# A change to a kernel

A Trainium2 kernel in raw Bass. Each change is traced through the code before it is run; then its result is given, and at the end why.

## The kernel

This version passes the check below. Parts that the changes do not touch are left out, as marked.

~~~python
from contextlib import ExitStack
import concourse.bass as bass
from concourse import mybir
ALU = mybir.AluOpType
ACT = mybir.ActivationFunctionType
F32 = mybir.dt.float32
I32 = mybir.dt.int32
U32 = mybir.dt.uint32
F16 = mybir.dt.float16
BF16 = mybir.dt.bfloat16
AX = mybir.AxisListType.X
P = 128
# ... lines 13 to 60 left out
def gnn(nc, x, src, dst, edge_attr, W1f, b1f, W2f, b2f, W1b, b1b, W2b, b2b, W1n, b1n, W2n, b2n, out):
    N, D = x.shape
    E = src.shape[0]
    DE = edge_attr.shape[1]
    H = W1f.shape[1]
    CE = P * U
    NCH = -(-E // CE)
    NCH += NCH % 2
    TILES = NCH * U
    PADS = NCH * CE - E
    TAILT, TAILP = divmod(E - (NCH - 1) * CE, P)
    assert 0 < E - (NCH - 1) * CE and TAILP
    WB = 4
    WIN = WB * P
    GB = 16
    SLACK = 12
    BIG = float(1 << 20)
# ... lines 78 to 83 stand in the diff
    SPARE_ROWS = 16
    RING = HALF + SPARE_ROWS
    BITS = 16
    V = 6
    PACK = 512 // V
    PACK_BANKS = -(-CTILES // PACK)
    SCRATCH = 32
    NT = -(-(N + P + PADS) // (P * 8)) * P * 8
    NQ = P * Q
    NN = N // NQ
    TAILN = (N - NN * NQ) // Q
    assert NN % 4 == 0 and TAILN * Q + NN * NQ == N and 0 < TAILN < P
    F = 2 * D + DE
    W0 = D + 1
    ZW = 528
    assert 2 * W0 * (NT // P) % ZW == 0 and ZW >= NT // P // NCH * 2 * D
    def dram(name, shape, dt):
# ... lines 101 to 103 left out
    means = [dram("means1", [NT, D], F32), dram("means2", [NT, D], F32), dram("y_rows", [NT, D], F32)]
# ... lines 105 to 119 left out
    with ExitStack() as ctx:
        scope = [ctx]
        def sb(name, shape, dt=F32):
            return ctx.enter_context(nc.sbuf_tensor(name, shape, dt))
        def sem(name):
            return scope[-1].enter_context(nc.semaphore(name))
        bank = [ctx.enter_context(nc.psum_tensor(f"bank{i}", [P, 512], F32)) for i in range(8)]
        ident = sb("ident", [P, P])
        before = sb("before", [P, U, P])
        trash = sb("trash", [P, 1])
        half = sb("half", [P, U])
        pad_row = sb("pad_row", [1, PADS], I32)
        zeros = sb("zeros", [P, ZW])
        col = [sb("src_col", [P, NCH, U], I32), sb("dst_col", [P, NCH, U], I32)]
        get = [sb("src_get", [P, NCH, U], I32), sb("dst_get", [P, NCH, U], I32)]
        get_row = sb("src_get_row", [P, NCH, U], I32)
        put_row = sb("src_put_row", [P, NCH, U], I32)
        trash_row = sb("trash_row", [P, 1])
        put_dst = sb("put_dst", [P, NCH, U], I32)
        rden = sb("rden", [P, NCH, U])
        eps = sb("eps", [P, 1])
# ... lines 141 to 146 stand in the diff
        b1e = sb("b1e", [2 * H, 1])
        b1nn = sb("b1nn", [2 * H, 1])
        b2e = sb("b2e", [1, 2 * D])
        b2nn = sb("b2nn", [P, Q, D])
        node_sums = sb("node_sums", [P, NBLK + SPAN, D])
        base_row = sb("base_row", [P, TILES], I32)
        hot_at = sb("hot_at", [P, NCH, U])
        steps = sb("steps", [P, WIN], F16)
        flag = sb("flag", [1, 1], I32)
        inactive = sb("inactive", [P, TILES])
        eps0 = sb("eps0", [P, 1])
# ... lines 158 to 164 stand in the diff
        def by_block(t, g, rows):
            return t[0:rows // P * P, :].rearrange("(b p) d -> p b d", p=P)[:, bass.ds(g * GB, GB), :]
        def by_run(t, g):
            return t[bass.ds(g * (GB * P), GB * P), :].rearrange("(p b) d -> p (b d)", p=P)
        def last_group(t, buf, store):
            full, rest = divmod(N - (NG - 1) * GB * P, P)
            at = (NG - 1) * GB * P
            whole = t[at:at + full * P, :].rearrange("(b p) d -> p b d", p=P)
            pairs = [(buf[:, 0:full, :], whole), (buf[0:rest, full:full + 1, :], t[at + full * P:N, :].unsqueeze(1))]
            return [(d, s) for s, d in pairs] if store else pairs
        def window_bases(c, eng):
            return nc.values_load_multi_w_load_instructions(
                base_row[0:1, bass.ds(c * U, U)], engines=[eng.engine], min_val=0, max_val=NBLK,
                skip_runtime_bounds_check_because="a base is an id below NT, over 128")[1]
        def front():
            with ExitStack() as lctx:
                def tmp(name, shape, dt=F32):
                    return lctx.enter_context(nc.sbuf_tensor(name, shape, dt))
                def pair(name, shape, dt=F32):
                    return [tmp(f"{name}{h}", shape, dt) for h in range(2)]
                scratch = node_sums[:, SCRATCH:, :].rearrange("p b d -> p (b d)")
                taken = [0]
                def carve(shape, dt=F32, size=4):
# ... lines 188 to 191 left out
                    assert taken[0] <= (NBLK + SPAN - SCRATCH) * D
# ... lines 193 to 224 left out
                lane_p, slot_no2 = carve([P, 1]), carve([P, TILES])
                lower, ones16, zeros16 = carve([P, P], BF16, 2), carve([P, P], BF16, 2), carve([P, P], BF16, 2)
                win_c, has_c, deg_c, share_c = (carve([P, CTILES]) for _ in range(4))
                neg_lane_no2 = carve([P, 1])
                taken[0] = 0
                chosen = [carve([P, U, WORDS]) for _ in range(2)]
                vals = carve([P, TILES, V], BF16, 2)
                pick = [carve([P, U, CW * P], BF16, 2) for _ in range(2)]
                packed = carve([P, CTILES, V])
                pick_far = [carve([P, CW * P]) for _ in range(2)]
                assert taken[0] <= nat_words
                FIRST = 5
                first_ids = tmp("first_ids", [P, FIRST * U], I32)
                into = tmp("into", [P, TILES, WB])
                into_c = tmp("into_c", [P, CTILES, WC])
                lane_at, lane_c_at = tmp("lane_at", [P, TILES]), tmp("lane_c_at", [P, CTILES])
                lane_no, one = tmp("lane_no", [P, P]), tmp("one", [P, 1])
# ... lines 242 to 248 stand in the diff
                             for t in x_in]
                ring = [tmp(f"ring{q}", [P, U, D]) for q in range(HALF)]
                ring += [t[:, U * q:U * q + U, :] for t in (*y_out, z, sq) for q in range(GB // U)]
                assert len(ring) == RING
                avg, var, rs, inv = (tmp(n, [P, GB]) for n in ("avg", "var", "rs", "inv"))
                def fsem(name):
                    handle = nc.alloc_semaphore(name="front_" + name)
                    front_sems.append(handle)
                    return handle
                (consts_ready, loaded, drawn, ids_in, pads_in, pad_written, emptied, halo_in, turned, ids_out, base_in,
                 ich, counted, nat_ready, runs_ready, bad_ready, place_ready, get_ready) = (fsem(n) for n in (
                     "consts_ready", "loaded", "drawn", "ids_in", "pads_in", "pad_written", "emptied", "halo_in",
                     "turned", "ids_out", "base_in", "ids_chain", "counted", "nat_ready", "runs_ready", "bad_ready",
                     "place_ready", "get_ready"))
                (dst_hot_ready, dst_hot_too, marked, table_ready, off_ready, src_hot_ready, src_hot_too, looked, chosen_ready, act_ready, ranked,
                 pick_ready, packed_ready, list_ready, lanes_off) = (
                     fsem(n) for n in (
# ... lines 266 to 283 left out
                def last_group_of(c):
                    return min((2 * U * c + SLACK + SPAN - 1) // GB, NG)
                def stores_of(q):
                    return len(range(q, NG, STORES))
                def group_of(g):
                    return node_sums[:, g * GB:min((g + 1) * GB, NBLK + SPAN), :]
                def tiles_of(k):
                    return CW if k else U
                def landed(n):
# ... lines 293 to 295 left out
                    return gathered[q], 16 * (sum(tiles_of(j) * whole for j in range(k)) + tiles_of(k) * (c // GATHERS + 1))
                def added_by(k, chunks):
                    return chunks + (k - 1) * NCH + U * NCH if k else U * chunks
                def early(c):
                    return ring[c // 2][:, CW * (c % 2):CW * (c % 2) + CW, :]
# ... lines 301 to 308 left out
                with nc.Block() as block:
                    @block.gpsimd
                    def _(pool):
# ... lines 312 to 326 left out
                        numbers(steps[:, :], [[1, WIN]])
# ... lines 328 to 338 left out
                        for n in range(NCH):
# ... lines 340 to 346 left out
                            for u in range(U):
                                pool.indirect_dma_start(
                                    ring[n % RING][:, u, :], None, x,
                                    bass.IndirectOffsetOnAxis((get[SRC][:, n, u:u + 1] if n >= FIRST else
                                                               first_ids[:, n * U + u:n * U + u + 1]).bitcast(U32), 0)
                                ).then_inc(gathered[n % GATHERS], 16)
                        pool.wait_ge(list_ready, 1)
                        pool.wait_ge(spread_ready, NCH)
                        for n in range(NCH, 3 * NCH):
                            k, c = divmod(n, NCH)
                            if c == 0:
                                for j in range(STORES):
                                    pool.wait_ge(stored[j], 16 * k * stores_of(j))
                            if c >= GATHERS:
                                pool.wait_ge(*landed(n - GATHERS))
                            if k == 2 and c >= LATE:
                                pool.wait_ge(spread_ready, n - LATE + 1)
# ... lines 364 to 371 stand in the diff
                        v = nc.vector
                        count = [0]
                        def step(ins):
                            count[0] += 1
                            ins.then_inc(ich, 1)
                            dve.wait_ge(ich, count[0])
                        v.memset(near[:, 0:HALO], -1).then_inc(emptied, 1)
                        v.memset(near[:, CE + HALO:], -1).then_inc(emptied, 1)
                        v.memset(zeros[:, :], 0.0)
                        for t in (w1e, w2e, w1n, w2n):
                            v.memset(t[:, :], 0.0).then_inc(emptied, 1)
# ... lines 383 to 388 stand in the diff
                        v.memset(zeros16, 0.0)
                        step(v.memset(ones_col, 1.0))
                        dve.wait_ge(ids_in, 16 * 4)
                        dve.wait_ge(pads_in, 32)
                        for k in (SRC, DST):
                            v.tensor_scalar(nat_f[k], nat[k], 0.0, None, ALU.add).then_inc(nat_ready, 1)
                        firsts = nat[DST].rearrange("q (a j) -> q a j", a=U)[:, :, 0:1]
                        assert P == 1 << 7
                        step(v.tensor_scalar(base_nat.unsqueeze(2), firsts, 7, None, ALU.arith_shift_right))
                        dve.wait_ge(consts_ready, 3)
                        step(v.scalar_tensor_tensor(out=base_near, in0=due, scalar=float(-SLACK), in1=base_nat,
                                                    op0=ALU.add, op1=ALU.max))
                        v.scalar_tensor_tensor(out=base_ok, in0=due, scalar=float(SLACK), in1=base_near,
                                               op0=ALU.add, op1=ALU.min).then_inc(nat_ready, 1)
                        for k in (SRC, DST):
                            dve.wait_ge(turned, k + 1)
                            for a in range(U):
# ... lines 406 to 443 left out
                        def rows_of(out, ids):
                            assert P == 128 and GB == 16
                            at = tuple(slice(0, m) for m in out.shape)
                            lo7, lo11, part = (t[at] for t in (blocks, groups, row_part))
                            step(v.tensor_scalar(lo7, ids, 7, None, ALU.arith_shift_right))
                            step(v.tensor_scalar(lo11, ids, 11, None, ALU.arith_shift_right))
                            step(v.tensor_scalar(part, ids, float(GB), None, ALU.mult))
                            step(v.scalar_tensor_tensor(out=part, in0=lo7, scalar=float(1 - GB * P), in1=part,
                                                        op0=ALU.mult, op1=ALU.add))
                            step(v.scalar_tensor_tensor(out=out, in0=lo11, scalar=float(GB * P - GB), in1=part,
# ... lines 454 to 471 left out
                        v.tensor_scalar(place, hot_at[:, :, :], -1.0, float(WIN), ALU.max, ALU.min).then_inc(place_ready, 1)
# ... lines 473 to 567 left out
                        for c in range(NCH):
                            h = c % 2
                            hold(dve, packed_ready, c - 1)
                            for u in range(U - (h == 0)):
                                w = P if u == 0 else CW * P
# ... lines 573 to 584 left out
                        step(v.scalar_tensor_tensor(out=has_c, in0=packed[:, :, 2], scalar=float(P), in1=packed[:, :, 1],
                                                    op0=ALU.mult, op1=ALU.add))
                        step(v.scalar_tensor_tensor(out=get_c[:, :], in0=has_c, scalar=float(P), in1=packed[:, :, 0],
                                                    op0=ALU.mult, op1=ALU.add))
                        step(v.tensor_scalar(deg_c, packed[:, :, 5], 1.0, None, ALU.max))
                        v.tensor_scalar(has_c, packed[:, :, 5], 0.0, None, ALU.is_gt)
                        step(v.reciprocal(share_c, deg_c))
                        step(v.tensor_tensor(out=share_c, in0=share_c, in1=has_c, op=ALU.mult))
                        rel_c, near_c = (t.rearrange("p (c j) -> p c j", j=CW) for t in (packed[:, :, 4], win_c))
                        for j in range(CW):
                            ins = v.tensor_scalar(near_c[:, :, j], rel_c[:, :, j], float(-NEXT * j), None, ALU.add)
                        step(ins)
                        for m in range(WC):
                            ins = v.scalar_tensor_tensor(out=into_c[:, :, m], in0=win_c, scalar=float(m), in1=share_c,
                                                         op0=ALU.is_equal, op1=ALU.mult)
                        step(v.tensor_tensor(out=win_c, in0=win_c, in1=has_c, op=ALU.mult))
                        v.tensor_reduce(top[:, 0:1], hot, AX, ALU.max)
# ... lines 602 to 608 stand in the diff
                        dve.wait_ge(counted, 1)
                        v.tensor_scalar(flag[:, :], bank[3][0:1, 0:1], 0.0, None, ALU.is_equal).then_inc(list_ready, 1)
                        def products(n):
                            k, c = divmod(n, NCH)
                            h = n % 2
                            dve.wait_ge(*landed(n))
                            rows = (ring[c % RING][:, :, :], early(c), late[c % LATE][:, :, :])[k]
                            t, w, weights = (CW, WC, into_c) if k else (U, WB, into)
                            hold(dve, summed, n - 1)
                            if k == 0:
                                v.tensor_scalar(lanes[h][:, U - 1, :], steps[:, 0:P], -2.0,
                                                lane_at[:, c * U + U - 1:c * U + U], ALU.mult, ALU.is_equal)
                            v.tensor_tensor(out=spread[h][:, :].rearrange("p (t w d) -> p t w d", t=t, w=w),
                                            in0=rows.unsqueeze(2).broadcast_to([P, t, w, D]),
                                            in1=weights[:, c * t:(c + 1) * t, :].unsqueeze(3).broadcast_to([P, t, w, D]),
                                            op=ALU.mult).then_inc(spread_ready, 1)
                        def adds(n):
                            k, c = divmod(n, NCH)
                            t, w = (1, SPAN) if k else (U, WB)
                            if k == 0:
                                dve.wait_ge(emptied_sums, last_group_of(c) + 1)
                            bases = nc.values_load_multi_w_load_instructions(
                                base_row[0:1, c * U:c * U + t], engines=[nc.vector.engine], min_val=0, max_val=NBLK,
                                skip_runtime_bounds_check_because="a base is bounded in its row")[1]
                            dve.wait_ge(summed, n + 1)
                            for u in range(t):
                                hold(dve, added, added_by(k, c) + u)
                                o = node_sums[:, bass.ds(bases[u], w), :]
# ... lines 637 to 693 left out
                    def _(pe):
# ... lines 695 to 744 left out
                        for c in range(NCH):
# ... lines 746 to 748 left out
                            for j in range(CW):
                                b, t = divmod(c * CW + j, PACK)
                                for u in range(j, U):
                                    ins = nc.tensor.matmul(bank[4 + b][:, t * V:(t + 1) * V],
                                                           pick[c % 2][:, u, j * P:(j + 1) * P], vals[:, c * U + u, :],
                                                           start=(u == j), stop=(u == U - 1))
                            ins.then_inc(packed_ready, 1)
                        pe.wait_ge(bad_ready, 1)
                        nc.tensor.matmul(bank[3][0:1, 0:1], bad, ones_col, start=True, stop=False)
                        nc.tensor.matmul(bank[3][0:1, 0:1], order_any, ones_col[0:NCH, :], start=False, stop=True
                                         ).then_inc(counted, 1)
                        for n in range(3 * NCH):
                            h, k = n % 2, n // NCH
                            t, w = (CW, WC * D) if k else (U, WB * D)
                            pe.wait_ge(lanes_ready, n + 1)
                            pe.wait_ge(spread_ready, n + 1)
                            hold(pe, added, added_by(*divmod(n - 1, NCH)) if n > 1 else 0)
# ... lines 766 to 775 stand in the diff
                                                           spread[h][:, u * w:(u + 1) * w], start=True, stop=True)
                            ins.then_inc(summed, 1)
                    @block.sync
                    def _(sp):
                        whole = (NCH - 1) * CE
                        for k, ids in ((SRC, src), (DST, dst)):
                            sp.dma_start(nat[k][0:NCH - 1, :], ids[0:whole].rearrange("(c e) -> c e", e=CE)
                                         ).then_inc(ids_in, 16)
                            sp.dma_start(nat[k][NCH - 1:NCH, 0:E - whole], ids[whole:E].unsqueeze(0)).then_inc(ids_in, 16)
                        sp.wait_ge(drawn, 1)
                        for k in (SRC, DST):
                            sp.dma_start(nat[k][NCH - 1:NCH, E - whole:], pad_row[:, :]).then_inc(pads_in, 16)
                        sp.wait_ge(ids_in, 64)
                        sp.wait_ge(pads_in, 32)
                        for k in (DST, SRC):
                            sp.dma_start(pad_ids[k].rearrange("(c e) -> c e", c=NCH), nat[k]).then_inc(pad_written, 16)
                        sp.wait_ge(nat_ready, 3)
                        sp.dma_start(base_dram.rearrange("(q a) -> q a", a=U), base_ok).then_inc(ids_out, 16)
# ... lines 794 to 826 left out
                        def load_x(g):
                            hold(sp, blended, g - 1)
                            sp.dma_start(x1_in[g % 2][:, :, :].rearrange("p b d -> p (b d)"), by_run(means[0], g)
# ... lines 830 to 835 left out
                        for k in range(2):
                            for g in range(NG):
# ... lines 838 to 847 left out
                                sp.dma_start(by_run(means[k], g), group_of(g).rearrange("p b d -> p (b d)")
                                             ).then_inc(stored[g % STORES], 16)
                                sp.dma_start(backward[k][bass.ds(g * (GB * P), GB * P), :].rearrange(
                                    "(p r) d -> p (r d)", p=P), zeros[:, 0:GB * D]).then_inc(zeroed, 16)
                        load_x(NG - 1)
                        for g in range(NG):
                            h = g % 2
                            sp.wait_ge(y_ready, g + 1)
                            sp.dma_start(by_run(means[2], g), y_out[h][:, :, :].rearrange("p b d -> p (b d)")
# ... lines 857 to 866 left out
                    def _(act):
# ... lines 868 to 911 left out
                        for c in range(0, NCH, 2):
                            i = c // 2
                            hold(act, pick_too, i - 1)
                            nc.scalar.activation(pick_far[i % 2], steps[:, 0:CW * P], ACT.Square,
# ... lines 916 to 924 left out
                        def lane_hots(n):
                            k, c = divmod(n, NCH)
                            h = n % 2
                            w, t, at = (CW, CW, lane_c_at) if k else (U, U - 1, lane_at)
# ... lines 929 to 935 left out
                            nc.scalar.activation(lanes[h][:, 0:t, :], off[:, 0:t, :], ACT.Relu, bias=one[:, 0:1],
# ... lines 937 to 963 left out
                        nc.scalar.copy(group_of(NG), zeros[:, 0:SPAN * D].rearrange("p (b d) -> p b d", d=D)
# ... lines 965 to 981 left out
        def get_col(k, c):
            return col[k][:, bass.ds(c, 1), :].rearrange("p a u -> p (a u)").unsqueeze(2)
        def layer(k):
# ... lines 985 to 992 left out
            with ExitStack() as lctx:
# ... lines 994 to 1012 left out
                with nc.Block() as block:
                    @block.sync
                    def _(sp):
# ... lines 1016 to 1018 left out
                        def body(c, h, j):
                            hold(sp, same_ready, c - 1)
                            sp.dma_start(rows[h][:, :], row_of[DST][bass.ds(c, 1), :].broadcast_to([P, CE])
                                         ).then_inc(rows_in[h], 16)
                            sp.dma_start(nxt[bass.ds(c * (per * P), per * P), :].rearrange("(p r) d -> p (r d)", p=P),
# ... lines 1024 to 1029 left out
                    def _(dve):
# ... lines 1031 to 1034 left out
                        def stage_get(c, h):
                            nc.vector.tensor_scalar(ix_get[h][:, :], get[SRC][:, bass.ds(c, 1), :].squeeze(1), 0.0,
                                                    None, ALU.add).then_inc(get_ready, 1)
                        def body(c, h, j):
# ... lines 1039 to 1048 left out
                            if k == 0:
# ... lines 1050 to 1053 left out
                                ids = col[DST][:, bass.ds(c, 1), :].squeeze(1)
# ... lines 1055 to 1060 left out
                                chain.step(nc.vector.tensor_scalar(put_dst[:, bass.ds(c, 1), :].squeeze(1), t1[:, :],
                                                                   2.0, None, ALU.mult))
                            else:
# ... lines 1064 to 1067 left out
                                r = rden[:, bass.ds(c, 1), :].squeeze(1)
# ... lines 1069 to 1084 left out
                            nc.vector.tensor_tensor(out=ix_put[h][:, :], in0=put_dst[:, bass.ds(c, 1), :].squeeze(1),
# ... lines 1086 to 1088 left out
                    def _(pool):
                        if k == 0:
                            pool.wait_ge(ones_set, 2)
                        def body(s, h, j, gather=True, scatter=True):
# ... lines 1093 to 1098 left out
                            for u in range(U):
                                if gather:
                                    pool.indirect_dma_start(
                                        got[h][:, u, 0:w_in], None, source,
                                        bass.IndirectOffsetOnAxis(ix_get[h][:, u:u + 1].bitcast(U32), 0)
                                    ).then_inc(gathered[h], 16)
                                if scatter:
                                    pool_hold(pool, scattered[u % 2], 16 * ((U // 2) * (s - 2) + u // 2))
                                    pool.indirect_dma_start(
                                        halves, bass.IndirectOffsetOnAxis(ix_put[h][:, u:u + 1].bitcast(U32), 0),
# ... lines 1109 to 1145 left out
        def node_views(t, width):
            main = t[0:NN * NQ, :].rearrange("(c p q) d -> c p (q d)", p=P, q=Q)
            tail = t[NN * NQ:N, :].rearrange("(p q) d -> p (q d)", q=Q)
            def view(c, parts):
                return tail if parts < P else main[bass.ds(c, 1), :, :].squeeze(0)
# ... lines 1151 to 1238 left out
        def edges_general():
            with ExitStack() as lctx:
# ... lines 1241 to 1258 left out
                with nc.Block() as block:
                    @block.sync
                    def _(sp):
                        def body(c, h, j):
                            hold(sp, same_ready, c - 1)
                            for k in (SRC, DST):
                                sp.dma_start(rows[k][h][:, :], row_of[k][bass.ds(c, 1), :].broadcast_to([P, CE])
# ... lines 1266 to 1271 left out
                            else:
                                sp.dma_start(feat[h][:, :, 2 * D:], attr_main[bass.ds(c, 1), :, :, :].squeeze(0)
# ... lines 1274 to 1276 left out
                    def _(pool):
                        def body(s, h, j, gather=True, scatter=True):
# ... lines 1279 to 1284 left out
                            for u in range(U):
                                for k, at in ((DST, 0), (SRC, D)):
                                    if gather:
                                        pool.indirect_dma_start(
                                            feat[h][:, u, at:at + D], None, y_table,
                                            bass.IndirectOffsetOnAxis(ix_get[k][h][:, u:u + 1].bitcast(U32), 0)
                                        ).then_inc(gathered[h], 16)
                                for k, at in ((DST, 0), (SRC, D)):
                                    if scatter:
                                        pool_hold(pool, scattered[k], 16 * (U * (s - 2) + u))
                                        pool.indirect_dma_start(
                                            flow_rows, bass.IndirectOffsetOnAxis(ix_put[k][h][:, u:u + 1].bitcast(U32), 0),
# ... lines 1297 to 1309 left out
                    def _(dve):
                        chain = Chain(dve, ech, 6)
                        v = nc.vector
                        def stage_get(c, h):
                            for k in (SRC, DST):
                                ins = v.tensor_scalar(ix_get[k][h][:, :], get[k][:, bass.ds(c, 1), :].squeeze(1), 0.0,
                                                      None, ALU.add)
                            ins.then_inc(get_ready, 1)
                        def body(c, h, j):
# ... lines 1319 to 1330 left out
                            ids = col[SRC][:, bass.ds(c, 1), :].squeeze(1)
# ... lines 1332 to 1342 left out
                            v.tensor_scalar(ix_put[DST][h][:, :], put_dst[:, bass.ds(c, 1), :].squeeze(1), 0.0, None,
# ... lines 1344 to 1394 left out
        def set_window(hot, c, u):
            return nc.vector.tensor_scalar(hot[:, u, :], steps[:, :], hot_at[:, bass.ds(c, 1), u:u + 1].squeeze(1),
                                           None, ALU.is_equal)
        def sum_windows(hot, parts, banks, w):
            for u in range(U):
                for m in range(WB):
                    at = ((u % 2) * WB + m) * W0
                    for i, part in enumerate(parts):
                        ins = nc.tensor.matmul(banks[u // 2][:, at:at + w], hot[:, u, m * P:(m + 1) * P],
                                               part[:, u, 0:w], start=(i == 0), stop=(i == len(parts) - 1))
            return ins
        def add_window(added, banks, base, u, w):
            t = node_sums[:, bass.ds(base, WB), 0:w]
            at = (u % 2) * WB * W0
            nc.vector.tensor_tensor(
                out=t, in0=t, in1=banks[u // 2][:, at:at + WB * W0].rearrange("p (m w) -> p m w", w=W0)[:, :, 0:w],
                op=ALU.add).then_inc(added, 1)
        def edges_fast():
            with ExitStack() as lctx:
                def buf(name, shape, dt=F32):
                    return lctx.enter_context(nc.sbuf_tensor(f"h_{name}", shape, dt))
                def pair(name, shape, dt=F32):
                    return [buf(f"{name}{h}", shape, dt) for h in range(2)]
                DS = D + 1
                rows, same = pair("rows", [P, CE], I32), pair("same", [P, U, 2 * P], BF16)
                at, y_win, pick = pair("at", [P, CE], F16), pair("y_win", [P, U, WB, D]), pair("pick", [P, WB, CE], BF16)
                y_hi, y_mid, y_lo = (buf(n, [P, U, WB, D], BF16) for n in ("y_hi", "y_mid", "y_lo"))
                y_rest = buf("y_rest", [P, U, WB, D])
                feat, feat_t, hid = pair("feat", [P, U, F]), pair("feat_t", [P, CE]), pair("hid", [2 * H, CE])
                sums = pair("sums", [P, U, DS])
                hi, mid_, lo = (pair(n, [P, U, 2 * D + 1], BF16) for n in ("hi", "mid", "lo"))
# ... lines 1426 to 1432 stand in the diff
                r0, z0, sq0 = pair("r0", [P, U, D]), buf("z0", [P, U, D]), buf("sq0", [P, U, D])
                avg0, var0, rs0, inv0 = (buf(n, [P, U]) for n in ("avg0", "var0", "rs0", "inv0"))
                away, later, put = (buf(n, [P, U]) for n in ("away", "later", "put"))
                node_of = buf("node_of", [P, WB])
                rank, weight, twice = buf("rank", [P, 1]), buf("weight", [P, 1]), buf("twice", [P, 1])
                ones16 = buf("ones16", [1, P], BF16)
                earlier = buf("earlier", [P, 1], BF16)
                b2_rest = [buf(f"b2_rest{i}", [1, 2 * D]) for i in range(2)]
                b2_part = [buf(f"b2_part{i}", [1, U, 2 * D], BF16) for i in range(3)]
                rows_in, attrs_in, scattered, at_in, y_in = (
                    [sem(f"h_{n}{h}") for h in range(2)]
                    for n in ("rows_in", "attrs_in", "scattered", "at_in", "y_in"))
                gathered = [sem(f"h_gathered{q}") for q in range(AHEAD)]
                r0_in, slot_in = [sem(f"h_r0_in{h}") for h in range(2)], [sem(f"h_slot_in{h}") for h in range(2)]
                z0_ready, sq0_ready, var0_ready, rs0_ready, y0_ready, zch = (sem(f"h_{n}") for n in (
                    "z0_ready", "sq0_ready", "var0_ready", "rs0_ready", "y0_ready", "source_chain"))
                unpack_ready, s_hi_ready, s_rest_ready, s_mid_ready, s_lo_ready = (sem(f"h_{n}") for n in (
# ... lines 1450 to 1466 left out
                with nc.Block() as block:
                    @block.sync
                    def _(sp):
                        def body(c, h, j, q, r):
                            hold(sp, z0_ready, c - 1, alone=True)
                            sp.dma_start(r0[h][:, :, :], rows0[:, bass.ds(c, 1), :].rearrange(
                                "p a (u d) -> p (a u) d", d=D)).then_inc(r0_in[h], 16)
                            hold(sp, pick_ready, c - 1, alone=True)
                            sp.dma_start(at[h][:, :], place_dram[bass.ds(c, 1), :].broadcast_to([P, CE])
# ... lines 1476 to 1478 left out
                            for u in range(U):
                                sp.dma_start(y_win[h][:, u, :, :], y_lanes[:, bass.ds(bases[u], WB), :]
                                             ).then_inc(y_in[h], 16)
                            hold(sp, unpack_ready, c - 1, alone=True)
                            sp.dma_start(slot_at[h][:, :], slot_dram[bass.ds(c, 1), :].broadcast_to([P, CE])
                                         ).then_inc(slot_in[h], 16)
                            hold(sp, turned, c - 1, alone=True)
                            if known(c, lambda c: c == NCH - 1):
                                sp.dma_start(feat[h][:, 0:TAILT, 2 * D:], attr_tail).then_inc(attrs_in[h], 16)
                                sp.dma_start(feat[h][0:TAILP, TAILT:TAILT + 1, 2 * D:], edge_attr[E - TAILP:E, :]
                                             .unsqueeze(1)).then_inc(attrs_in[h], 16)
                            else:
                                sp.dma_start(feat[h][:, :, 2 * D:], attr_main[bass.ds(c, 1), :, :, :].squeeze(0)
                                             ).then_inc(attrs_in[h], 16)
                            hold(sp, same_ready, c - 1, alone=True)
                            sp.dma_start(rows[h][:, :], row_of[SRC][bass.ds(c, 1), :].broadcast_to([P, CE])
                                         ).then_inc(rows_in[h], 16)
                        edges_over(sp, body)
                    @block.gpsimd
                    def _(pool):
                        for n in range(NCH + AHEAD):
                            m = n - AHEAD
                            if n < NCH:
# ... lines 1502 to 1509 stand in the diff
                                pool.wait_ge(sums_ready, m + 1)
                                for u in range(U):
                                    if u % 2 == 0:
                                        hold(pool, scattered[u // 2], 16 * (U // 2) * m)
                                    pool.indirect_dma_start(
                                        backward[u // 2], bass.IndirectOffsetOnAxis(
                                            ix_put[m % 2][:, u:u + 1].bitcast(U32), 0),
                                        sums[m % 2][:, u, 0:D], None, compute_op=ALU.add).then_inc(scattered[u // 2], 16)
                        for half_sem in scattered:
                            pool.wait_ge(half_sem, 16 * U // 2 * NCH)
                    @block.vector
                    def _(dve):
                        chain = Chain(dve, ech, 3)
                        v = nc.vector
                        setup = Chain(dve, set_up, 12)
                        setup.step(v.tensor_scalar(rank[:, :], trash[:, :], float(-N), None, ALU.add))
                        setup.step(v.tensor_scalar(rank[:, :], rank[:, :], -1.1, 70.0, ALU.mult, ALU.add))
                        for j in range(CW):
# ... lines 1528 to 1535 left out
                        for i, t in enumerate((b2e, b2_rest[0])):
# ... lines 1537 to 1547 left out
                        def unpack_hots(c, h, j):
                            hold(dve, slot_in[h], 16 * (j + 1))
                            hold(dve, turned, c - 1)
                            for a in range(CW):
                                ins = v.tensor_scalar(unpack[h][:, a, :], slot_at[h][:, :], slot_of[:, a:a + 1], None,
                                                      ALU.is_equal)
                            ins.then_inc(unpack_ready, 1)
                        def src_rest(c, q):
                            hold(dve, s_hi_ready, c + 1)
                            v.tensor_tensor(out=s_rest[:, :, :], in0=y_src[q][:, :, :], in1=s_parts[0][:, :, :],
# ... lines 1558 to 1574 left out
                        def finish0(c, h):
                            hold(dve, rs0_ready, c + 1)
                            zchain.step(v.reciprocal(inv0[:, :], rs0[:, :]))
                            zchain.step(v.tensor_tensor(out=inv0[:, :], in0=inv0[:, :], in1=inactive[:, bass.ds(c * U, U)],
# ... lines 1579 to 1631 left out
                        def targets(c, h):
                            chain.body(c)
                            ids = put_row[:, bass.ds(c, 1), :].squeeze(1)
# ... lines 1635 to 1652 left out
                        def body(c, h, j, q, r):
# ... lines 1654 to 1665 left out
                            if ahead:
                                spread0(c + 1)
                                src_rest(c + 1, (q + 1) % AHEAD)
# ... lines 1669 to 1686 left out
                    def _(pe):
                        def y_at_dst(c, h, j):
# ... lines 1689 to 1692 left out
                            for u in range(U):
                                for m in range(WB):
                                    for i, part in enumerate(parts):
                                        ins = nc.tensor.matmul(
                                            y_bank[:, u * D:(u + 1) * D], pick[h][:, m, u * P:(u + 1) * P],
                                            part[:, u, m, :], start=(m == i == 0),
                                            stop=(m == WB - 1 and i == len(parts) - 1))
                            ins.then_inc(picked, 1)
                        def flow_products(c, h):
                            hold(pe, rest_ready, c)
                            for i, part in enumerate(b2_part):
                                nc.tensor.matmul(flow_bank[:, 0:U * 2 * D], ones16[:, :],
                                                 part[:, :, :].rearrange("p u w -> p (u w)"), start=(i == 0), stop=False)
# ... lines 1706 to 1710 left out
                        def flow_sums(c, h):
# ... lines 1712 to 1716 left out
                            for u in range(U):
                                o = sums_bank[:, u * DS:(u + 1) * DS]
                                own, other = same[h][:, u, u % 2 * P:(u % 2 + 1) * P], same[h][:, u ^ 1, u % 2 * P:(u % 2 + 1) * P]
                                for i, part in enumerate(parts):
                                    nc.tensor.matmul(o, own, part[:, u, D:], start=(i == 0), stop=False)
                                if u % 2:
                                    ins = nc.tensor.matmul(o[:, D:], other, earlier[:, :], start=False, stop=True)
                                else:
                                    for i, part in enumerate(parts):
                                        nc.tensor.matmul(o[:, 0:D], other, part[:, u + 1, D:2 * D], start=False, stop=(i == 2))
                            ins.then_inc(summed, 1)
                            hold(pe, hot_ready, c + 1)
                            hold(pe, added, U * c)
                            sum_windows(hot[h], (hi[h], mid_[h], lo[h]), win_banks, D).then_inc(windowed, 1)
                        def body(c, h, j, q, r):
                            hold(pe, y0_ready, c + 1)
                            hold(pe, attrs_in[h], 16 * (j + 1) + 16 * known(c, lambda c: c == NCH - 1))
                            hold(pe, placed, c + 1)
                            hold(pe, turned_out, c - 1)
                            for u in range(U):
                                nc.tensor.transpose(bank[h][0:F, u * P:(u + 1) * P], feat[h][:, u, :], ident[:, :])
                            hold(pe, unpack_ready, c + 1)
# ... lines 1739 to 1745 stand in the diff
                                y_at_dst(c + 1, 1 - h, j + h)
                            hold(pe, turned_out, c + 1)
                            hold(pe, hid_ready, c)
                            nc.tensor.matmul(hid_bank[:, :], w1e[:, :], feat_t[h][:, :], start=True, stop=True
                                             ).then_inc(hid_mm, 1)
                            if not known(c, lambda c: c < 1):
                                flow_sums(c - 1, 1 - h)
                            flow_products(c, h)
                        pe.wait_ge(set_up, 12)
                        pe.wait_ge(weight_ready, 3)
                        y_at_dst(0, 0, 0)
                        edges_over(pe, body)
                        flow_sums(NCH - 1, 1)
                    @block.scalar
                    def _(act):
                        def split(c, h):
                            hold(act, flow_mm, c + 1)
# ... lines 1763 to 1781 left out
                        def src_hi(c, q, r):
                            hold(act, gathered[q], 16 * CW * (r + 1))
                            hold(act, turned, c)
                            nc.scalar.copy(s_parts[0][:, :, :], y_src[q][:, :, :]).then_inc(s_hi_ready, 1)
# ... lines 1786 to 1800 left out
                        def body(c, h, j, q, r):
# ... lines 1802 to 1809 left out
                            if ahead:
                                square0(c + 1)
                                src_hi(c + 1, (q + 1) % AHEAD, r + (q + 1) // AHEAD)
# ... lines 1813 to 1842 left out
        def nodes_out(fast):
            n = "s" if fast else "n"
            tail_parts = P if fast else TAILN
            with ExitStack() as lctx:
# ... lines 1847 to 1871 left out
                with nc.Block() as block:
# ... lines 1873 to 1891 left out
                    def _(pool):
                        def body(c, h, j, parts):
                            if fast:
                                pool_hold(pool, turned, 2 * (c - 1))
                                nc.gpsimd.tensor_copy(fb[h][:, :, 0:D], node_sums[:, bass.ds(c * GB, GB), 0:D]
# ... lines 1897 to 1948 left out
                    def _(act):
# ... lines 1950 to 1961 left out
                        def load_y(c, h):
                            hold(act, z_ready, c - 1)
                            act.dma_start(yb[h][:, :, :], y_lanes[:, bass.ds(c * GB, GB), :]).then_inc(y_in[h], 16)
# ... lines 1965 to 2006 left out
                    def _(dve):
# ... lines 2008 to 2035 left out
                        def spread(c, h, parts):
# ... lines 2037 to 2039 left out
                        def body(c, h, j, parts):
# ... lines 2041 to 2043 left out
                            if not (isinstance(c, int) and c == 0):
                                spread(c - 1, 1 - h, P)
                        over_chunks(dve, body)
                        norm(NN - 1, 1, NN // 2 - 1, P)
                        spread(NN, 0, tail_parts)
# ... lines 2049 to 2082 left out
~~~

## The check

Each version is built for the chip and then run in the instruction-level simulator with its race detector on. The run must end, and the outputs must be finite and agree with the reference within bounds. A version can fail by a data race, a semaphore race, a deadlock, NaN or inf, wrong values, a read of memory that it has not written, or a refusal by the build. The simulator fills memory that was never written with NaN and refuses most reads of bytes that still belong to an earlier tile.

## Change 1, to the kernel above

~~~diff
--- before.py
+++ after.py
@@ -78,6 +78,8 @@
     CW = 2
     WC = 8
     NEXT = 3
+    LATE = 8
+    FILLED = (P, P - 16)
     SPAN = NEXT * (CW - 1) + WC
     CTILES = NCH * CW
     HALF = NCH // 2
@@ -141,6 +143,7 @@
         ones = sb("ones", [1, P])
         w1e = sb("w1e", [P, 2 * H])
         get_c = sb("get_c", [P, CTILES], I32)
+        late = [sb(f"late{q}", [P, CW, D]) for q in range(LATE)]
         w2e = sb("w2e", [2 * H, 2 * D])
         w1n = sb("w1n", [4 * D, 2 * H])
         w2n = sb("w2n", [2 * H, 2 * D])
@@ -158,7 +161,6 @@
         SRC, DST = 0, 1
         STORES = 4
         GATHERS = 8
-        LATE = 8
         HALO = 16
         WH = CE + 2 * HALO
         assert BPT == 2 and WB * D == P and GB == 16
@@ -242,7 +244,6 @@
                 eps16 = tmp("eps16", [P, 1])
                 off = tmp("off", [P, U, P])
                 lanes, spread = pair("lanes", [P, U, P]), pair("spread", [P, U * WB * D])
-                late = [tmp(f"late{q}", [P, CW, D]) for q in range(LATE)]
                 x_in, x1_in, y_out = pair("x_in", [P, GB, D]), pair("x1_in", [P, GB, D]), pair("y_out", [P, GB, D])
                 z, sq = tmp("z", [P, GB, D]), tmp("sq", [P, GB, D])
                 src_rows += [t[:, :, :].rearrange("p b d -> p (b d)").bitcast(F16).rearrange("p (c e) -> p c e", c=2)
@@ -364,8 +365,8 @@
                             row = early(c) if k == 1 else late[c % LATE][:, :, :]
                             for j in range(CW):
                                 pool.indirect_dma_start(
-                                    row[:, j, :], None, means[k - 1],
-                                    bass.IndirectOffsetOnAxis(get_c[:, CW * c + j:CW * c + j + 1].bitcast(U32), 0)
+                                    row[0:FILLED[j], j, :], None, means[k - 1],
+                                    bass.IndirectOffsetOnAxis(get_c[0:FILLED[j], CW * c + j:CW * c + j + 1].bitcast(U32), 0)
                                 ).then_inc(gathered[c % GATHERS], 16)
                     @block.vector
                     def _(dve):
@@ -383,6 +384,8 @@
                         v.memset(ones[:, :], 1.0)
                         v.memset(eps[:, :], EPS)
                         v.memset(eps16[:, :], 16 * EPS)
+                        for t in late:
+                            v.memset(t[:, :, :], 0.0)
                         v.memset(eps0[:, :], EPS / 1.5625)
                         v.memset(one[:, :], 1.0)
                         v.memset(ones16, 1.0)
@@ -602,7 +605,7 @@
                         v.tensor_reduce(top[:, 2:3], win_c, AX, ALU.max)
                         step(v.tensor_reduce(top[:, 3:4], win_c, AX, ALU.min))
                         v.tensor_scalar(bads[:, 3:4], top[:, 3:4], 0.0, None, ALU.is_lt)
-                        for i, over_it in enumerate((WIN, CW * P + 1, WC)):
+                        for i, over_it in enumerate((WIN, sum(FILLED) + 1, WC)):
                             ins = v.tensor_scalar(bads[:, i:i + 1], top[:, i:i + 1], float(over_it), None, ALU.is_ge)
                         step(ins)
                         v.tensor_reduce(bad, bads, AX, ALU.add).then_inc(bad_ready, 1)
@@ -766,10 +769,11 @@
                             if k:
                                 both = (WC - NEXT) * D
                                 nc.tensor.matmul(bank[h][:, 0:w], lanes[h][:, 0, :], spread[h][:, 0:w], start=True, stop=False)
-                                nc.tensor.matmul(bank[h][:, NEXT * D:w], lanes[h][:, 1, :], spread[h][:, w:w + both],
+                                nc.tensor.matmul(bank[h][:, NEXT * D:w], lanes[h][0:FILLED[1], 1, :],
+                                                 spread[h][0:FILLED[1], w:w + both],
                                                  start=False, stop=True)
-                                ins = nc.tensor.matmul(bank[h][:, w:SPAN * D], lanes[h][:, 1, :],
-                                                       spread[h][:, w + both:2 * w], start=True, stop=True)
+                                ins = nc.tensor.matmul(bank[h][:, w:SPAN * D], lanes[h][0:FILLED[1], 1, :],
+                                                       spread[h][0:FILLED[1], w + both:2 * w], start=True, stop=True)
                             else:
                                 for u in range(t):
                                     ins = nc.tensor.matmul(bank[h][:, u * w:(u + 1) * w], lanes[h][:, u, :],
@@ -1426,7 +1430,7 @@
                 rest, hot = pair("rest", [P, U, 2 * D]), pair("hot", [P, U, WIN], BF16)
                 ix_put = pair("put_src", [P, U], I32)
                 AHEAD = 4
-                y_src = [buf(f"y_src{q}", [P, CW, D]) for q in range(AHEAD)]
+                y_src = late[0:AHEAD]
                 slot_at, unpack = pair("slot_at", [P, CE], F16), pair("unpack", [P, CW, CE], BF16)
                 s_rest, s_parts = buf("s_rest", [P, CW, D]), [buf(f"s_part{i}", [P, CW, D], BF16) for i in range(3)]
                 slot_of = buf("slot_of", [P, CW])
@@ -1502,8 +1506,9 @@
                                 hold(pool, s_rest_ready, n - AHEAD + 1)
                                 for j in range(CW):
                                     pool.indirect_dma_start(
-                                        y_src[n % AHEAD][:, j, :], None, means[2],
-                                        bass.IndirectOffsetOnAxis(get_c[:, CW * n + j:CW * n + j + 1].bitcast(U32), 0)
+                                        y_src[n % AHEAD][0:FILLED[j], j, :], None, means[2],
+                                        bass.IndirectOffsetOnAxis(
+                                            get_c[0:FILLED[j], CW * n + j:CW * n + j + 1].bitcast(U32), 0)
                                     ).then_inc(gathered[n % AHEAD], 16)
                             if m >= 0:
                                 pool.wait_ge(put_ready, m + 1)
@@ -1739,7 +1744,8 @@
                             hold(pe, s_lo_ready, c + 1)
                             for a in range(CW):
                                 for i, part in enumerate(s_parts):
-                                    ins = nc.tensor.matmul(bank[h][3 * D:, :], part[:, a, :], unpack[h][:, a, :],
+                                    ins = nc.tensor.matmul(bank[h][3 * D:, :], part[0:FILLED[a], a, :],
+                                                           unpack[h][0:FILLED[a], a, :],
                                                            start=(a == i == 0), stop=(a == CW - 1 and i == 2))
                             ins.then_inc(turned, 1)
                             if not known(c, lambda c: c == NCH - 1):
~~~

### Trace

**Step 1. Inventory, in diff order.**
- Constants: `LATE = 8` moves up; `FILLED = (P, P - 16)`, that is (128, 112).
- `late`: eight `[P, CW, D]` F32 buffers, now made with `sb`, alive for the whole kernel.
- The second `LATE` is removed, and so is the `tmp` allocation of `late` in `front`.
- Pool gathers of layers k = 1 and 2: destination and offsets cut to `0:FILLED[j]`; `gathered` keeps its increments.
- Vector: eight added memsets of `late`.
- Overflow test: `CW * P + 1` (257) becomes `sum(FILLED) + 1` (241).
- PE, `if k:` branch: the j = 1 matmuls contract over 112 partitions, into `bank[h]`.
- `y_src` becomes `late[0:AHEAD]`; its Pool gathers are cut likewise.
- PE: the unpack matmul into `bank[h][3 * D:, :]` contracts over `FILLED[a]`.

**Step 2. Names and space.** `LATE` and `D` exist before `late` is built. `front`, through its closure, finds the outer `late` and `LATE`. `assert ... WB * D == P` with `WB = 4` gives D = 32, so one buffer is 2·32·4 = 256 bytes per partition and eight take 2 KiB. `front` is unchanged in total, `edges_fast` gains 1 KiB, and the other scopes 2 KiB. NCH and N are not printed, so a full sum cannot be formed. The growth is small.

**Step 3. Added memsets: who is ordered after them?** They follow `v.memset(eps16...)` and carry no increment. The first Pool writes to `late` are the k = 2 gathers. Pool has by then passed `pool.wait_ge(list_ready, 1)` and `pool.wait_ge(spread_ready, NCH)`. `list_ready` is incremented by a Vector instruction far below, after many `step(...)` calls and `dve.wait_ge(counted, 1)`. The Trainium skill's PSUM page calls the Vector queue strict FIFO; its Vector page warns that a directly following read can still see stale data. Here dozens of completed, waited-on instructions lie between, such as `step(v.memset(ones_col, 1.0))`, so the memset data has drained. Neighbours write other tensors and the counts of `emptied` do not change. The added zeroing is ordered before both the gathers and the reads in `products`.

**Step 4. k = 1: what lies in rows 112 to 127 of column j = 1?** `early(c)` is `ring[c // 2][:, CW * (c % 2):...]`. For c = 0 the unfilled spot is `ring[0][112:128, 1, :]`; for c = 1 it is column 3 of the same buffer; for the last c = NCH−1 it is column 3 of `ring[HALF-1]`. Is it written at all? In k = 0, `for n in range(NCH)` gathers into `ring[n % RING][:, u, :]` for all U columns and all 128 partitions, and n runs past every index under HALF. So each spot holds a finite row of `x`. U is 4, since `hid` has CE columns in a 512-column bank and `early` needs four columns.

**Step 5. Is that stale read ordered?** `products` waits `dve.wait_ge(*landed(n))` for every k = 0 chunk before any k = 1 one, so the x gathers have landed. The overwriting k = 1 gathers wait for `spread_ready` NCH, as before. `landed` counts 16 per DMA; a 112-partition DMA still carries `.then_inc(gathered[c % GATHERS], 16)`, and the DMA page says the sequencer or engines always bring that to 16. The product in `spread` is stale x times `into_c`, finite. The matmul then leaves those partitions out.

**Step 6. k = 2 reuse.** c = 0..7 write `late[0..7]`; c = 8 returns to `late[0]` after `pool.wait_ge(spread_ready, n - LATE + 1)`, which is the product of chunk 0 of that layer; the last chunk follows the same formula. Rows 112 to 127 of j = 1 stay zero, and no printed line writes them again.

**Step 7. The cut matmuls.** Operands are `lanes[h][0:112, 1, :]` and `spread[h][0:112, w:w + both]`: both start at partition 0 and share K = 112. Output widths: w = WC·D = 256, NEXT·D = 96, both = 160, so columns 96:256 match 160; the third writes 256:352 from 96 columns. The third uses `start=True` in the same bank after the accumulating pair finished; the bits are cleared but the data remain, as the PSUM page states. The order is unchanged.

**Step 8. Could a real slot fall in the dropped sixteen?** Slots with j = 1 start at 128, so 112 hold ranks up to 240. The old limit flagged a count of 257 and up for a capacity of 256; the new one flags 241 and up for 240. The two agree with their capacities. `top[:, 1:2]` is written in lines left out. An input with more than 240 occupied slots clears `flag`; `edges_general` and `layer` use neither `get_c` nor `late` in their printed lines. The path is then slower, and its selection lines are not printed.

**Step 9. `y_src` in the fast edge phase.** n = 0..3 gather into `late[0..3]`; n = 4 returns to slot 0 behind `hold(pool, s_rest_ready, n - AHEAD + 1)`, value 1, and the last n follows likewise. Front-phase readers of `late` are Vector products in the earlier Block, and the earlier `y_src` already had to be apart from front memory. `src_hi` copies all 128 partitions of `y_src`; rows 112 to 127 of column 1 are the memset zeros, so nothing unwritten is met. `s_rest` subtracts equal zeros. Without the memset these would have been reads of unwritten memory; the loop over `late` closes that.

**Step 10. Unpack matmul.** `part[0:112, 1, :]` has M = 32, `unpack[h][0:112, 1, :]` has N = 512, the output is partitions 96 to 127, one bank. Both operands are BF16 from partition 0, and the column tile is still at 96. The a = 0 matmul carries the only start, over the same outputs. Slots 112 to 127 hold zeros, so the sum is unchanged.

**Step 11. Index operands.** `row[0:FILLED[j], j, :]` pairs with `get_c[0:FILLED[j], ...]`, equal partition counts, one offset per partition, inside I32 memory written before `list_ready`.

**Step 12. Weighing.** No step leaves a fault standing. The residual doubts are the space total and the hidden fallback choice. The riskiest new access is the full-height read of `y_src` in `src_hi` over rows no gather fills; `v.memset(t[:, :, :], 0.0)` closes it. The forecast is that the version will pass.

Verdict before the run: it passes the check (chance of passing: 87 in 100).

### Result

The version passed the check. It also gave the right result on a Trainium2 chip.

## Why change 1 passed

A near version read memory that it had not written, or went out of bounds:

~~~text
RuntimeError: Attempt to read data for sbuf tensor h_y_src0 (id: 155) accessed memory that's potentially conflicting with
  - ring17 (line 183, 
~~~

From that version to this one:

~~~diff
--- before.py
+++ after.py
@@ -79,4 +79,5 @@
     WC = 8
     NEXT = 3
+    LATE = 8
     FILLED = (P, P - 16)
     SPAN = NEXT * (CW - 1) + WC
@@ -143,4 +144,5 @@
         w1e = sb("w1e", [P, 2 * H])
         get_c = sb("get_c", [P, CTILES], I32)
+        late = [sb(f"late{q}", [P, CW, D]) for q in range(LATE)]
         w2e = sb("w2e", [2 * H, 2 * D])
         w1n = sb("w1n", [4 * D, 2 * H])
@@ -160,5 +162,4 @@
         STORES = 4
         GATHERS = 8
-        LATE = 8
         HALO = 16
         WH = CE + 2 * HALO
@@ -244,5 +245,4 @@
                 off = tmp("off", [P, U, P])
                 lanes, spread = pair("lanes", [P, U, P]), pair("spread", [P, U * WB * D])
-                late = [tmp(f"late{q}", [P, CW, D]) for q in range(LATE)]
                 x_in, x1_in, y_out = pair("x_in", [P, GB, D]), pair("x1_in", [P, GB, D]), pair("y_out", [P, GB, D])
                 z, sq = tmp("z", [P, GB, D]), tmp("sq", [P, GB, D])
@@ -1431,5 +1431,5 @@
                 ix_put = pair("put_src", [P, U], I32)
                 AHEAD = 4
-                y_src = [buf(f"y_src{q}", [P, CW, D]) for q in range(AHEAD)]
+                y_src = late[0:AHEAD]
                 slot_at, unpack = pair("slot_at", [P, CE], F16), pair("unpack", [P, CW, CE], BF16)
                 s_rest, s_parts = buf("s_rest", [P, CW, D]), [buf(f"s_part{i}", [P, CW, D], BF16) for i in range(3)]
~~~

The gathers that feed `y_src` now write `y_src[n % AHEAD][0:FILLED[j], j, :]`, so for column 1, with `FILLED = (P, P - 16)` partitions 112 to 127 of that column receive nothing. The consumer still takes the whole buffer: `nc.scalar.copy(s_parts[0][:, :, :], y_src[q][:, :, :])`. That full-height read is the easiest place to break.

`y_src = late[0:AHEAD]` keeps it right. `late` comes from `sb`, so its bytes stay its own for the whole kernel; `v.memset(t[:, :, :], 0.0)` zeroes them, and every gather into `late` stops at partition 112 in column 1. The copy meets zeros, and the matmul cuts to `part[0:FILLED[a], a, :]`.

The near version lacks no memset, since none appears in the difference. It zeroed a `late` made by `tmp` in `front`, while `y_src` was a fresh `buf` in `edges_fast`. Its message names `h_y_src0` and `ring17`: the new buffer lay on bytes of an earlier front buffer, and its sixteen ungathered rows still belonged to that buffer. The message does not name the reader; it is likely the copy in `src_hi`, because `src_rest` waits on `s_hi_ready`. The rule, that most reads of bytes still belonging to an earlier tile are refused, comes from the check, and the message shows one such refusal.

The trace in hindsight. The forecast was right. Step 9 decided it: it found the full-height copy and the zeros under it.

Step 9 is false where it says "the earlier `y_src` already had to be apart from front memory": the message shows `h_y_src0` over bytes of `ring17`, a front buffer. The permanent `late` gives that separation. Step 12's memset closes the read only together with `y_src = late[0:AHEAD]`, since the near version has the memset and fails.

The other numbers recount: 128 + 112 = 240, limit 241, columns 96 to 256 and 256 to 352, and first reuse waits 2·NCH + 1 and 1.

The pass settles the space doubt of step 2. Step 8 rested on left-out lines for `top[:, 1:2]` and the choice of path; nothing printed shows whether an input over 240 slots was run.

To carry over. When a gather is cut to fewer partitions, find each read that still spans the full buffer, and check that the unfilled rows were initialised in that same allocation and not in one of an earlier scope.
